# A change to a kernel

A Trainium2 kernel in raw Bass. Each change is traced through the code before it is run; then its result is given, and at the end why.

## The inputs

From the reference program:

~~~python
kernel_name = 'mk_gnn_preln_d4_gnn_r32_98f1df'
~~~

The reference program's inputs, by name, type and shape:

~~~text
x: float32 [50000, 64]
src: int32 [50000]
dst: int32 [50000]
edge_attr_64: float32 [50000, 64]
edge_weight: float32 [50000]
edge_weight1: float32 [50000, 1]
L0_gnn_W_f: float32 [192, 64]
L0_gnn_b_f: float32 [64]
L0_gnn_W_s: float32 [192, 64]
L0_gnn_b_s: float32 [64]
L1_gnn_W1: float32 [129, 64]
L1_gnn_b1: float32 [64]
L1_gnn_W2: float32 [64, 64]
L1_gnn_b2: float32 [64]
L2_gnn_W1l: float32 [64, 320]
L2_gnn_b1l: float32 [320]
L2_gnn_W1r: float32 [64, 320]
L2_gnn_b1r: float32 [320]
L2_gnn_att1: float32 [5, 64]
L2_gnn_bias1: float32 [64]
L2_gnn_W2l: float32 [64, 320]
L2_gnn_b2l: float32 [320]
L2_gnn_W2r: float32 [64, 320]
L2_gnn_b2r: float32 [320]
L2_gnn_att2: float32 [5, 64]
L2_gnn_bias2: float32 [64]
L2_gnn_Wfc: float32 [64, 64]
L2_gnn_bfc: float32 [64]
L3_gnn_W: float32 [64, 64]
L3_gnn_b: float32 [64]
L3_gnn_gamma: float32 [64]
L3_gnn_beta: float32 [64]
~~~

## The kernel

This version passes the check below. Parts that the changes do not touch are left out, as marked.

~~~python
from contextlib import ExitStack
import concourse.bass as bass
from concourse import mybir
F32 = mybir.dt.float32
BF16 = mybir.dt.bfloat16
I32 = mybir.dt.int32
ALU = mybir.AluOpType
ACT = mybir.ActivationFunctionType
AX = mybir.AxisListType
ds = bass.ds
P = 128
N = 50000
E = 50000
C = 64
# ... lines 15 to 19 left out
BLK = 4
PAIRS = TILES // (2 * BLK)
WIN = 2
NB = TILES // BLK
UN = 4
RINGS = 4
LEAD = 6
# ... lines 27 to 33 left out
MOVED = 128
# ... lines 35 to 67 left out
def loop(eng, n, body, peel=1):
# ... lines 69 to 72 left out
def need(eng, sem, count):
    if not (isinstance(count, int) and count <= 0):
        eng.wait_ge(sem, count)
# ... lines 76 to 166 left out
def setup(nc, io, S):
# ... lines 168 to 171 left out
    with Phase(nc) as ctx:
# ... lines 173 to 210 left out
        b0, cut, whole = sb("b0", [3, 2 * C]), sb("cut", [3, 3, 2 * C]), sb("whole", [3, 2 * C])
# ... lines 212 to 281 left out
        with nc.Block() as block:
# ... lines 283 to 475 left out
            def _(pe):
# ... lines 477 to 489 left out
                for c in range(4):
                    for n, row in enumerate((upto, hi, far_upto)):
                        mm = nc.tensor.matmul(turned_col[0:CT, n, c:c + 1], row[0:1, c * CT:(c + 1) * CT], ones[0:1, 0:1], start=True, stop=True)
                mm.then_inc(s_ends, 1)
# ... lines 494 to 496 left out
                for n, left in enumerate((None, wide_diff)):
                    for c in range(4):
                        mm = nc.tensor.matmul(counted[:, n, :], ones[0:CT, :] if left is None else left[:, c, :], passed[:, c, :],
                                              start=(c == 0), stop=(c == 3))
                mm.then_inc(s_ends, 1)
# ... lines 502 to 514 left out
        def sb(name, shape, deep=DEEP):
# ... lines 516 to 651 left out
def node_tables(nc, S):
# ... lines 653 to 655 left out
    with Phase(nc) as ctx:
# ... lines 657 to 659 left out
        def sb(n, shape, deep=DEEP):
            return [ctx.enter_context(nc.sbuf_tensor(f"{n}_{name}_{k}", shape, F32)) for k in range(deep)]
# ... lines 662 to 665 left out
        abp = [ctx.enter_context(nc.psum_tensor(f"abp_{name}_{b}", [P, 2, 4, 2 * C], F32)) for b in range(2)]
# ... lines 667 to 674 left out
        with nc.Block() as block:
# ... lines 676 to 742 left out
            def _(pe):
# ... lines 744 to 751 left out
                def multiply(g):
                    for b, (first, count) in enumerate(PARTS):
                        pe.wait_ge(n_hT, 2 * g + b + 1)
                        need(pe, n_ab, 2 * (g - 1) + b + 1)
                        for j in range(count):
                            for half in range(2):
                                mm = nc.tensor.matmul(abp[b][:, half, j, :], hT[g % TWO][SIDES[half], (first + j) * P:(first + j + 1) * P],
                                                      wab[SIDES[half], :], start=True, stop=True)
                        mm.then_inc(n_prod, 1)
                for g in range(G + 1):
                    if g < G:
                        turn(g)
                    if g >= 1:
                        multiply(g - 1)
# ... lines 766 to 773 left out
def blocks(eng, body, lead=LEAD, unroll=UN):
    for n in range(lead):
        body(n, n, 0)
    with eng.Fori(0, (NB - lead) // unroll) as i:
        for u in range(lead, lead + unroll):
            body(i * unroll + u, u, i)
def has(n, least):
    return not (isinstance(n, int) and n < least)
class NodeSums:
    def __init__(self, nc, S, ctx, name, width, on_act=BLK, picks_on_act=0, deep=RINGS):
        self.nc, self.S, self.width, self.on_act, self.picked_first, self.deep = nc, S, width, on_act, BLK - picks_on_act, deep
# ... lines 785 to 791 stand in the diff
        self.picked_too = ctx.sem(f"picked_too_{name}") if picks_on_act else None
    def hot(self, act, n, u):
        hot = self.hots[u % self.deep]
        need(act, self.summed, BLK * (n - self.deep + 1))
        for t in range(self.on_act):
            ins = self.nc.scalar.activation(hot[:, t, :], self.S["iota_n"][:, 0:P], ACT.Abs, scale=-1.0,
# ... lines 798 to 800 left out
        ours = hot[:, 0:self.on_act, :]
        self.nc.scalar.activation(ours, ours, ACT.Relu, scale=-1.0, bias=1.0).then_inc(self.hot_ready, 1)
    def match(self, dve, n, u):
        count = BLK - self.on_act
        need(dve, self.summed, BLK * (n - self.deep + 1))
        self.nc.vector.tensor_tensor(self.hots[u % self.deep][:, self.on_act:BLK, :], wide(self.S["iota_n"][:, 0:P], 1, count),
                                     wide(self.S["rel"][:, ds(n * BLK + self.on_act, count)], 2, P), ALU.is_equal).then_inc(self.matched, 1)
    def pick(self, dve, n, u, m):
        tiles = slice(0, self.picked_first)
        need(dve, self.summed, BLK * (n - 1))
        self.nc.vector.tensor_tensor(self.split[u % 2][:, tiles, :, :], wide(m[:, tiles, :], 2, WIN),
                                     wide(self.S["part_of"][:, ds(n * BLK, self.picked_first), :], 3, self.width), ALU.mult).then_inc(self.picked, 1)
    def pick_too(self, act, n, u, m):
        need(act, self.summed, BLK * (n - 1))
        for t in range(self.picked_first, BLK):
            for w in range(WIN):
                ins = self.nc.scalar.activation(self.split[u % 2][:, t, w, :], m[:, t, :], ACT.Copy, scale=self.S["part_of"][:, ds(n * BLK + t, 1), w])
        ins.then_inc(self.picked_too, 1)
    def multiply(self, pe, n, u):
# ... lines 820 to 847 stand in the diff
        self.table = table
        def sb(n, shape, count, dt=F32):
            return [ctx.enter_context(nc.sbuf_tensor(f"{n}_{name}_{k}", shape, dt)) for k in range(count)]
        self.near, self.relb, self.hotT = sb("near", [P, BLK, WIN, C], RINGS), sb("relb", [P, BLK * P], RINGS, BF16), sb("hotT", [P, WIN, BLK * P], 2)
        self.left, self.far = sb("left", [P, 1], RING, I32), sb("far", [P, 1], RING)
# ... lines 853 to 859 left out
    def turns(self, eng, body):
        n = eng.value_load(self.S["extra_n"][0:1, 1:2], min_val=1, max_val=EXTRA // RING)
        with eng.Fori(1, n + 1) as i:
# ... lines 863 to 869 left out
        def body(i):
            for k in range(RING):
                pool.wait_ge(self.left_ready[k], 2 * i)
                pool.wait_ge(self.rest_out[k], 16 * i)
                self.nc.gpsimd.tensor_tensor(self.spare[k][:, :], self.S["iota_p"][:, 0:1], self.S["iota_p"][:, 0:1], ALU.add).then_inc(self.asked[k], 1)
                self.nc.gpsimd.indirect_dma_start(out=self.rest[k], out_offset=None, in_=self.table[0:(TILES + 1) * P, :],
                                                  in_offset=bass.IndirectOffsetOnAxis(ap=self.left[k][:, 0:1], axis=0)).then_inc(self.rest_in[k], 16)
        self.turns(pool, body)
    def mask_rest(self, dve):
        def body(i):
            a = self.tiles(dve, i, 0, TILES - 1)
            for k in range(RING):
                self.nc.vector.tensor_copy(self.left[k][:, :], self.S["dst_i"][:, ds(a[k], 1)]).then_inc(self.left_ready[k], 1)
                self.nc.vector.tensor_scalar(self.far[k][:, :], self.S["ahead"][:, ds(a[k], 1)], float(WIN * P), None,
# ... lines 884 to 895 left out
        def body(i):
            a = self.tiles(sp, i, 1, TILES + EXTRA - 1)
            for k in range(RING):
                sp.wait_ge(self.masked[k], i)
                sp.dma_start(self.S["rest_d"][:, ds(a[k], 1), :].rearrange("p a c -> p (a c)"), self.rest[k]).then_inc(self.rest_out[k], 16)
            for k in range(RING):
                sp.wait_ge(self.rest_out[k], 16 * i + 16)
# ... lines 903 to 912 left out
    def load(self, sp, n, u):
# ... lines 914 to 919 left out
        for t in range(BLK):
            sp.dma_start(self.near[k][:, t, :, :], self.table[ds(first[t], WIN * P), :].rearrange("(p w) c -> p w c", w=WIN)).then_inc(self.near_in[k], 16)
# ... lines 922 to 925 left out
    def hot(self, dve, n, u, i):
        dve.wait_ge(self.relb_in[u % RINGS], 16 * (i + u // RINGS + 1))
        need(dve, self.z_used, n - 1)
        for w in range(WIN):
            ins = self.nc.vector.tensor_scalar(self.hotT[u % 2][:, w, :], self.relb[u % RINGS][:, :], self.S["iota_p"][:, w:w + 1], None, ALU.is_equal)
        ins.then_inc(self.hotT_ready, 1)
    def turn(self, pe, n, u, i, zTp, gathered, step=2, between=None):
# ... lines 933 to 936 left out
        for r in range(0, BLK, step):
# ... lines 938 to 941 left out
            for w in range(WIN):
                for t in range(r, r + step):
                    cols = slice(t * P, (t + 1) * P)
                    mm = self.nc.tensor.matmul(zTp[SIDES[1 - t % 2], cols], self.near[k][:, t, w, :], self.hotT[u % 2][:, w, cols], start=False,
                                               stop=(w == WIN - 1), skip_group_check=True)
        mm.then_inc(self.z_used, 1)
class NearTerms:
    def __init__(self, nc, S, ctx, name, source, dest, z, z_used, width):
        self.nc, self.S, self.z, self.z_used = nc, S, z, z_used
        self.source, self.dest = source, dest
        def sb(n, shape, count, dt=F32):
            return [ctx.enter_context(nc.sbuf_tensor(f"{n}_{name}_{k}", shape, dt)) for k in range(count)]
        self.near, self.relb, self.hotT = sb("near", [P, BLK, WIN, width], RINGS), sb("relb", [P, BLK * P], RINGS, BF16), sb("hotT", [P, WIN, BLK * P], 2)
# ... lines 955 to 971 left out
        def body(i):
            for k in range(RING):
                pool.wait_ge(self.left_ready[k], 4 * i)
                pool.wait_ge(self.far_out[k], 16 * i)
                self.nc.gpsimd.tensor_tensor(self.spare[k][:, :], self.S["iota_p"][:, 0:1], self.S["iota_p"][:, 0:1], ALU.add).then_inc(self.asked[k], 1)
                for rows, table, at in ((self.ours, self.source, self.from_i), (self.theirs, self.dest, self.to_i)):
                    self.nc.gpsimd.indirect_dma_start(out=rows[k], out_offset=None, in_=table[:, :],
                                                      in_offset=bass.IndirectOffsetOnAxis(ap=at[k][:, 0:1], axis=0)).then_inc(self.far_in[k], 16)
# ... lines 980 to 1007 left out
        def body(i):
            for k in range(RING):
                sp.wait_ge(self.joined[k], i)
                sp.dma_start(self.source[ds(i * (RING * P) + (TILES + 1 - RING + k) * P, P), :], self.ours[k]).then_inc(self.far_out[k], 16)
            for k in range(RING):
                sp.wait_ge(self.far_out[k], 16 * i + 16)
# ... lines 1014 to 1025 left out
    def load(self, sp, n, u):
# ... lines 1027 to 1032 left out
        for t in range(BLK):
            sp.dma_start(self.near[k][:, t, :, :], self.dest[ds(first[t], WIN * P), :].rearrange("(p w) c -> p w c", w=WIN)).then_inc(self.near_in[k], 16)
    def arrived(self, eng, u, i):
        eng.wait_ge(self.near_in[u % RINGS], 16 * BLK * (i + u // RINGS + 1))
    def hot(self, dve, n, u, i):
        dve.wait_ge(self.relb_in[u % RINGS], 16 * (i + u // RINGS + 1))
        need(dve, self.z_used, n - 1)
        for w in range(WIN):
            ins = self.nc.vector.tensor_scalar(self.hotT[u % 2][:, w, :], self.relb[u % RINGS][:, :], self.S["iota_p"][:, w:w + 1], None, ALU.is_equal)
        ins.then_inc(self.hotT_ready, 1)
def staggered(eng, lag, first, then, between=None):
    for n in range(LEAD):
# ... lines 1045 to 1047 left out
    with eng.Fori(0, (NB - LEAD) // UN) as i:
        for u in range(LEAD, LEAD + UN):
            first(i * UN + u, u)
            then(i * UN + u - lag, u - lag)
# ... lines 1052 to 1055 left out
def gated_edges(nc, io, S):
    h_d, m_rows, ident = S["h_d"], S["m_d"][:, 0:TILES * C].rearrange("p (b c) -> p b c", c=C), S["ident"]
    LAST_E = E - (NB - 1) * BLK * P
    with Phase(nc) as ctx:
# ... lines 1060 to 1062 left out
        def ring(n, shape, count=RINGS):
            return [ctx.enter_context(nc.sbuf_tensor(f"{n}_{name}_{k}", shape, F32)) for k in range(count)]
        def ps(n, shape, count=2):
            return [ctx.enter_context(nc.psum_tensor(f"{n}_{name}_{k}", shape, F32)) for k in range(count)]
# ... lines 1067 to 1070 left out
        sums = NodeSums(nc, S, ctx, name, C, on_act=2, deep=2)
# ... lines 1072 to 1077 left out
        near = NearRows(nc, S, ctx, name, h_d, z, z_used)
        with nc.Block() as block:
            @block.gpsimd
            def _(pool):
                near.fetch_rest(pool)
                near.gather(pool, gathered)
            @block.sync
            def _(sp):
                near.store_rest(sp)
                blocks(sp, lambda n, u, i: near.load(sp, n, u))
            @block.tensor
            def _(pe):
                def turn(n, u, i):
# ... lines 1091 to 1098 left out
                    near.turn(pe, n, u, i, zTp, gathered, BLK, turn_att)
                def project(n, u):
# ... lines 1101 to 1111 left out
                                         skip_group_check=True)
                    for t in range(BLK):
                        rows, q = slice(t % 2 * C, (t % 2 + 1) * C), t // 2
                        mm = nc.tensor.matmul(pre[k][:, t % 2, q, :], aT[k][rows, q * P:(q + 1) * P], S["w0a"][rows, :], start=False, stop=True,
                                              skip_group_check=True)
# ... lines 1117 to 1127 stand in the diff
                def store(n, u):
                    act.wait_ge(m_ready, n + 1)
                    act.dma_start(m_rows[:, ds(n * BLK, BLK), :], m[u % RINGS][:, :, :]).then_inc(m_out[u % RINGS], 16)
                def fetch(n, u):
                    k = u % RINGS
                    need(act, att_used, n - RINGS + 1)
                    if isinstance(n, int) and n == NB - 1:
# ... lines 1135 to 1146 left out
                def gates(n, u):
# ... lines 1148 to 1158 left out
                    act.wait_ge(f_step, 2 * n + 2)
                    for t in range(BLK):
                        nc.scalar.activation(sg[k][:, t, :], ef[k][:, t, :], ACT.Exp, scale=-1.0,
                                             bias=S["gate"][:, ds(n * BLK + t, 1)]).then_inc(sg_ready, 1)
                def body(n, u, i):
# ... lines 1164 to 1174 stand in the diff
                    fetch(n, n)
                for n in range(LEAD):
                    body(n, n, 0)
                with act.Fori(0, (NB - LEAD) // UN - 1) as i:
                    for u in range(LEAD, LEAD + UN):
# ... lines 1180 to 1188 stand in the diff
            @block.vector
            def _(dve):
                for k in range(RINGS):
                    ms = nc.vector.memset(att[k][:, :, :], 0.0)
                ms.then_inc(s_blank, 1)
                near.mask_rest(dve)
                def message(n, u):
                    k = u % 2
                    dve.wait_ge(sg_ready, (BLK + 1) * n + 1)
                    for half in range(2):
                        part = by_half(ln[k])[:, half]
                        nc.vector.scalar_tensor_tensor(out=part, in0=pre[k][:, half, 0:2, C:2 * C], scalar=0.0, in1=part,
                                                       op0=ALU.max, op1=ALU.add).then_inc(soft_ready, 1)
                    dve.wait_ge(sg_ready, (BLK + 1) * (n + 1))
                    dve.wait_ge(soft_ready, 2 * (n + 1))
                def finish_message(n, u, r):
                    need(dve, m_out[u % RINGS], 16 * r)
                    nc.vector.tensor_tensor(m[u % RINGS][:, :, :], ln[u % 2][:, :, :], sg[u % 2][:, :, :], ALU.mult).then_inc(m_ready, 1)
                def pick(n, u):
# ... lines 1208 to 1235 stand in the diff
    with Phase(nc) as ctx:
        name = "e1"
        def sem(n):
            return ctx.sem(f"{n}_{name}")
        def ring(n, shape, count=RINGS, dt=F32):
            return [ctx.enter_context(nc.sbuf_tensor(f"{n}_{name}_{k}", shape, dt)) for k in range(count)]
        def one(n, shape, dt=F32):
            return ring(n, shape, 1, dt)[0]
        def ps(n, shape, count=2):
            return [ctx.enter_context(nc.psum_tensor(f"{n}_{name}_{k}", shape, F32)) for k in range(count)]
# ... lines 1246 to 1248 left out
        sums = NodeSums(nc, S, ctx, name, C)
# ... lines 1250 to 1258 left out
        near = NearTerms(nc, S, ctx, name, h_d, S["g_d"], z, z_used, C)
        with nc.Block() as block:
            @block.gpsimd
            def _(pool):
                nc.gpsimd.iota(iota_hi[:, :], pattern=[[1, TILES]], base=-TILES // 2, channel_multiplier=0,
                               allow_small_or_imprecise_dtypes=True).then_inc(s_iota, 1)
                near.fetch_far(pool)
                near.gather(pool, gathered)
            @block.sync
            def _(sp):
                ew = io["edge_weight1"].rearrange("n a -> a n")
                ew_rows = ew[0, 0:(NB - 1) * BLK * P].rearrange("(n r h e) -> n r h e", r=2, h=2, e=P)
                def load(n, u):
                    k = u % RINGS
                    near.load(sp, n, u)
                    sp.dma_start(aux[k][:, :, :], ew_rows[ds(n, 1)].rearrange("n r h e -> (n h) r e")).then_inc(aux_in[k], 32)
                def load_last(n, u):
                    k, r0 = u % RINGS, n * BLK * P
                    near.load(sp, n, u)
                    sp.dma_start(aux[k][:, 0, :], io["edge_weight1"][r0:r0 + 2 * P, :].rearrange("(h e) a -> h (e a)", h=2)).then_inc(aux_in[k], 16)
                    sp.dma_start(aux[k][0:1, 1, 0:LAST_E - 2 * P], ew[:, r0 + 2 * P:E]).then_inc(aux_in[k], 16)
                near.store_far(sp)
                sp.wait_ge(s_blank, 1)
                for n in range(LEAD):
                    load(n, n)
                with sp.Fori(0, (NB - LEAD) // UN - 1) as i:
                    for u in range(LEAD, LEAD + UN):
                        load(i * UN + u, u)
                for n in range(NB - UN, NB):
                    (load if n < NB - 1 else load_last)(n, n)
            @block.tensor
            def _(pe):
                def turn(n, u, i):
# ... lines 1292 to 1299 left out
                    near.arrived(pe, u, i)
                    pe.wait_ge(near.hotT_ready, n + 1)
                    for q in range(2):
                        for w in range(WIN):
                            for t in (2 * q, 2 * q + 1):
                                mm = nc.tensor.matmul(up[SIDES[t % 2], q * P:(q + 1) * P], near.near[k][:, t, w, :],
                                                      near.hotT[u % 2][:, w, t * P:(t + 1) * P], start=False, stop=(w == WIN - 1), skip_group_check=True)
                    mm.then_inc(z_used, 1)
                def second(n, u):
# ... lines 1309 to 1312 left out
                    for q in range(2):
                        mm = nc.tensor.matmul(to[:, 2 * q:2 * q + 2, :].rearrange("p h c -> p (h c)"), uT[u % 2][:, q * P:(q + 1) * P], S["w1b"][:, :],
                                              start=False, stop=True, skip_group_check=True)
                    mm.then_inc(mp_ready, 1)
                def degrees(n, u):
                    pe.wait_ge(lo_hi, n + 1)
                    for t in range(BLK):
                        mm = nc.tensor.matmul(count[:, :], hot_lo[u % 2][:, t, :], hot_hi[u % 2][:, t, :],
                                              start=(isinstance(n, int) and n == 0 and t == 0), stop=False, skip_group_check=True)
                    mm.then_inc(counted, 1)
                def body(n, u, i):
                    turn(n, u, i)
                    if has(n, 1):
                        second(n - 1, u + 1)
                        degrees(n - 1, u + 1)
                    if has(n, 2):
                        sums.multiply(pe, n - 2, u + UN - 2)
                blocks(pe, body)
                second(NB - 1, NB - 1)
                degrees(NB - 1, NB - 1)
                for n in range(NB - 2, NB):
                    sums.multiply(pe, n, n)
# ... lines 1335 to 1338 left out
            def _(act):
                def store(n, u):
                    act.wait_ge(m_ready, n + 1)
                    act.dma_start(m_rows[:, ds(n * BLK, BLK), :], m[u % RINGS][:, :, :]).then_inc(m_out[u % RINGS], 16)
# ... lines 1343 to 1347 left out
                def body(n, u, i):
                    k = u % 2
                    if has(n, 1):
                        sums.hot(act, n - 1, u + UN - 1)
# ... lines 1352 to 1354 left out
                    if has(n, 1):
                        take(n - 1, u + UN - 1, i + (u - 1) // RINGS)
                    if has(n, 2):
                        store(n - 2, u + 2)
                blocks(act, body)
                sums.hot(act, NB - 1, NB - 1)
                take(NB - 1, NB - 1, (NB - 1) // RINGS)
                for n in range(NB - 2, NB):
                    store(n, n)
# ... lines 1364 to 1366 left out
            def _(dve):
# ... lines 1368 to 1384 left out
                near.join_far(dve)
# ... lines 1386 to 1389 left out
                        nc.vector.tensor_scalar(hot_lo[u % 2][:, t, :], iota_lo[:, :], lof[:, at], None, ALU.is_equal)
                        ins = nc.vector.tensor_scalar(hot_hi[u % 2][:, t, :], iota_hi[:, :], hif[:, at], None, ALU.is_equal)
                    ins.then_inc(lo_hi, 1)
                def message(n, u):
                    dve.wait_ge(m_ready, n + 1)
# ... lines 1395 to 1410 stand in the diff
                nc.vector.tensor_copy(S["deg_out"][:, :], count[:, :])
def copied_edges(nc, S):
    m_rows = S["m_d"][:, 0:TILES * C].rearrange("p (b c) -> p b c", c=C)
    with Phase(nc) as ctx:
        name = "e3"
        z = [ctx.enter_context(nc.sbuf_tensor(f"z_{name}_{k}", [P, BLK, C], F32)) for k in range(RINGS)]
        sums = NodeSums(nc, S, ctx, name, C)
        gathered, stored = ([ctx.sem(f"{n}_{name}_{k}") for k in range(RINGS)] for n in ("gathered", "stored"))
        s_clear = ctx.sem(f"s_clear_{name}")
        with nc.Block() as block:
# ... lines 1421 to 1432 left out
            def _(sp):
                def body(n, u, i):
                    k = u % RINGS
                    sp.wait_ge(gathered[k], 16 * BLK * (i + u // RINGS + 1))
                    sp.dma_start(m_rows[:, ds(n * BLK, BLK), :], z[k][:, :, :]).then_inc(stored[k], 16)
                blocks(sp, body)
# ... lines 1439 to 1441 left out
            def _(pe):
                def body(n, u, i):
                    sums.multiply(pe, n, u)
                blocks(pe, body)
            @block.vector
            def _(dve):
                nc.vector.memset(S["acc"][:, 0:(TILES + 1) * C], 0.0).then_inc(s_clear, 1)
                def pick(n, u, i):
                    dve.wait_ge(gathered[u % RINGS], 16 * BLK * (i + u // RINGS + 1))
                    sums.pick(dve, n, u, z[u % RINGS])
# ... lines 1452 to 1461 stand in the diff
                    sums.hot(act, n, u)
                blocks(act, body)
def extra_pass(nc, S, which):
    width = {2: AW, 3: C + H}.get(which, C)
    m_rows = S["m_d"][:, 0:TILES * width].rearrange("p (b c) -> p b c", c=width)
    sums_to = S["acc_h"][:, :, 0:width] if which in (2, 3) else S["acc3"]
    with Phase(nc) as ctx:
        name = f"r{which}"
        m = [ctx.enter_context(nc.sbuf_tensor(f"m_{name}_{k}", [P, width], F32)) for k in range(RING)]
        at = [ctx.enter_context(nc.sbuf_tensor(f"at_{name}_{k}", [P, 1], F32)) for k in range(RING)]
        hot = [ctx.enter_context(nc.sbuf_tensor(f"hot_{name}_{k}", [P, WIN * P], F32)) for k in range(RING)]
        part = [ctx.enter_context(nc.psum_tensor(f"part_{name}_{k}", [P, WIN, width], F32)) for k in range(RING)]
        m_in, at_ready, hot_ready, summed, added = (
            [ctx.sem(f"{n}_{name}_{k}") for k in range(RING)] for n in ("m_in", "at_ready", "hot_ready", "summed", "added"))
        def all_turns(eng, body):
            n = eng.value_load(S["extra_n"][0:1, 0:1], min_val=1, max_val=EXTRA // RING)
            with eng.Fori(1, n + 1) as i:
# ... lines 1479 to 1483 left out
        with nc.Block() as block:
            @block.sync
            def _(sp):
                for k in range(RING):
                    sp.sem_inc(summed[k], 1)
                def body(i):
                    a = load(sp, 0, i)
                    for k in range(RING):
                        sp.wait_ge(summed[k], i)
                        sp.dma_start(m[k][:, :], m_rows[:, ds(a[k], 1), :].rearrange("p a c -> p (a c)")).then_inc(m_in[k], 16)
                all_turns(sp, body)
            @block.tensor
            def _(pe):
                def body(i):
                    for k in range(RING):
                        pe.wait_ge(hot_ready[k], i)
                        pe.wait_ge(m_in[k], 16 * i)
                        pe.wait_ge(added[k], i)
                        for w in range(WIN):
                            mm = nc.tensor.matmul(part[k][:, w, :], hot[k][:, w * P:(w + 1) * P], m[k][:, :], start=True, stop=True)
                        mm.then_inc(summed[k], 1)
                all_turns(pe, body)
            @block.vector
            def _(dve):
                for k in range(RING):
                    dve.sem_inc(added[k], 1)
                def body(i):
# ... lines 1511 to 1514 left out
                    for k in range(RING):
                        dve.wait_ge(at_ready[k], i)
                        nc.vector.tensor_scalar(hot[k][:, :], S["iota_n"][:, :], at[k][:, 0:1], None, ALU.is_equal).then_inc(hot_ready[k], 1)
                    for k in range(RING):
                        dve.wait_ge(summed[k], i + 1)
                        if k > 0:
                            dve.wait_ge(added[k - 1], i + 1)
                        x = sums_to[:, ds(b[k], WIN), :]
                        nc.vector.tensor_tensor(x, x, part[k][:, :, :], ALU.add).then_inc(added[k], 1)
                    dve.wait_ge(added[RING - 1], i + 1)
                all_turns(dve, body)
class Scan:
    def __init__(self, nc, ctx, acc, g):
        R, W = SP_ROWS, SCAN_W
# ... lines 1529 to 1538 left out
    def load_logits(self, eng, al_d, to, part, side, t0, t1, sem):
        T, W = SCAN_T, SCAN_W
        for h in range(H):
            eng.dma_start(to[h * T + t0:h * T + t1, :],
                          al_d[part * 2 * H + AL_ROWS[side][h], t0 * W:t1 * W].rearrange("(t e) -> t e", e=W)).then_inc(sem, 16)
# ... lines 1544 to 1562 left out
def attention_logits(nc, S, g):
# ... lines 1564 to 1566 left out
    with Phase(nc) as ctx:
# ... lines 1568 to 1570 left out
        def sb(n, shape, count=2):
            return [ctx.enter_context(nc.sbuf_tensor(f"{n}_{name}_{k}", shape, F32)) for k in range(count)]
        z, zT, logit = sb("z", [P, BLK, P], RINGS), sb("zT", [P, BLK * P]), sb("logit", [P, BLK * P])
        leak = sb("leak", [P, NQ, BLK * P])
        zTp = [ctx.enter_context(nc.psum_tensor(f"zTp_{name}_{k}", [P, BLK * P], F32)) for k in range(2)]
        tp = [ctx.enter_context(nc.psum_tensor(f"tp_{name}_{q}", [P, BLK * P], F32)) for q in range(NQ)]
        alp = ctx.enter_context(nc.psum_tensor(f"alp_{name}", [P, BLK * P], F32))
# ... lines 1578 to 1580 left out
        near = NearRows(nc, S, ctx, name, table, z, z_used)
# ... lines 1582 to 1586 left out
        with nc.Block() as block:
# ... lines 1588 to 1592 left out
            def _(sp):
# ... lines 1594 to 1600 left out
                def store(n, u):
                    store_rows(n, u % 2)
# ... lines 1603 to 1617 left out
            def _(pe):
                def contract(n, k):
# ... lines 1620 to 1627 left out
                    for x, left, q, cols in ((0, acat[:, 4, :], 4, HALVES[0]), (1, acat[:, 4, :], 4, HALVES[1]),
                                             (2, acat[:, 3, :], 3, HALVES[0]), (3, alate[:, :], 3, HALVES[1])):
                        mm = nc.tensor.matmul(alp[strip(x), cols], left, leak[k][:, q, cols], start=False, stop=True, skip_group_check=True)
                    mm.then_inc(alp_ready, 1)
# ... lines 1632 to 1634 left out
                def project_whole(n, k):
                    pe.wait_ge(zT_ready, n + 1)
                    for q in range(3):
                        need(pe, leak_ready, (NQ + 2) * (n - 1) + q + 1)
                        for side, left in enumerate((wcat, wswap)):
                            mm = nc.tensor.matmul(by_side(tp[q])[:, side], left[:, q, :], by_side(zT[k])[:, side], start=True, stop=True)
                        mm.then_inc(t_ready, 1)
                def project_halves(n, k):
                    for q in range(2):
                        for side, left in enumerate((wcat, wswap)):
                            rows = SIDES[1 - side]
                            mm = nc.tensor.matmul(tp[3 + side][:, q * 2 * P:(q + 1) * 2 * P].rearrange("p (r e) -> p r e", e=P), left[rows, 3 + q, :],
                                                  by_side(zT[k])[rows, side], start=True, stop=True)
                            if q == 1:
                                mm.then_inc(t_ready, 1)
                def body(n, u, i):
                    turn(n, u, i)
                    if has(n, 1):
                        project_whole(n - 1, (u + 1) % 2)
                    if has(n, 2):
                        contract(n - 2, u % 2)
                    if has(n, 1):
                        project_halves(n - 1, (u + 1) % 2)
# ... lines 1658 to 1705 left out
                def body(n, u, i):
                    near.hot(dve, n, u, i)
                    if has(n, 1):
                        take_rows(n - 1, u - 1, i)
                    if isinstance(n, int):
                        scans.masks(dve, chain, n)
# ... lines 1712 to 1720 left out
def softmax_stats(nc, S, g):
# ... lines 1722 to 1725 left out
    with Phase(nc) as ctx:
# ... lines 1727 to 1741 left out
        with nc.Block() as block:
# ... lines 1743 to 1747 left out
            def _(pe):
                for turn, (held_f, held_b) in enumerate(((ppf, ppb), (pf, pb))):
# ... lines 1750 to 1756 left out
                    for n in range(2):
                        mm = nc.tensor.matmul(pcol[0:R, n:n + 1], row[0:1, n, :], ident[0:1, 0:1], start=True, stop=True)
                    mm.then_inc(s_q, 1)
# ... lines 1760 to 1843 left out
def attention_messages(nc, S, g):
    WIDTH = AW if g == 0 else C + H
    al, als, m_rows = S["al"], S["als"], S["m_d"][:, 0:TILES * WIDTH].rearrange("p (b c) -> p b c", c=WIDTH)
# ... lines 1847 to 1856 left out
    with Phase(nc) as ctx:
        name = f"m{g}"
        def sem(n):
            return ctx.sem(f"{n}_{name}")
        def ring(n, shape, count=RINGS):
            return [ctx.enter_context(nc.sbuf_tensor(f"{n}_{name}_{k}", shape, F32)) for k in range(count)]
# ... lines 1863 to 1869 stand in the diff
        def slot(u, q):
            return 2 if q else u % 2
        with nc.Block() as block:
            @block.sync
            def _(sp):
# ... lines 1875 to 1877 left out
                def store(n, u):
                    sp.wait_ge(m_ready, n + 1)
                    sp.wait_ge(als_in, n + 1)
                    sp.dma_start(m_rows[:, ds(n * BLK, BLK), :], m[u % RINGS][:, :, :]).then_inc(m_out[u % RINGS], 16)
                def body(n, u, i):
                    load(n, u)
                    if has(n, RINGS - 1):
                        store(n - RINGS + 1, u + UN - RINGS + 1)
                blocks(sp, body)
                for n in range(NB - RINGS + 1, NB):
                    store(n, n)
# ... lines 1889 to 1891 left out
            def _(pe):
                def project(n, u):
                    for q in range(2):
                        need(pe, weighted, 2 * n if q else 2 * n - 3)
                        for half in range(2):
                            rows = slice(half * C, (half + 1) * C)
                            mm = nc.tensor.matmul(xl[slot(u, q)][:, half, 0:HC], hs[u % RINGS][rows, q * P:(q + 1) * P], wl[rows, :], start=True, stop=True)
                        mm.then_inc(xl_ready, 1)
                def body(n, u, i):
                    pe.wait_ge(hs_in[u % RINGS], 16 * (i + u // RINGS + 1))
                    project(n, u)
                    if has(n, 2):
                        sums.multiply(pe, n - 2, u + UN - 2)
                blocks(pe, body)
                for n in range(NB - 2, NB):
                    sums.multiply(pe, n, n)
            @block.scalar
            def _(act):
                def pick(n, u):
                    act.wait_ge(m_ready, n + 1)
                    act.wait_ge(als_in, n + 1)
                    sums.pick_too(act, n, u, m[u % RINGS])
                def body(n, u, i):
                    if has(n, 2):
                        pick(n - 2, u + UN - 2)
                    sums.hot(act, n, u)
                    need(act, sums.picked, n - RINGS + 1)
                    need(act, m_out[u % RINGS], 16 * (i + u // RINGS))
                    nc.scalar.copy(m[u % RINGS][:, :, C:C + H], als[:, ds(n * BLK, BLK), :]).then_inc(als_in, 1)
                blocks(act, body)
                for n in range(NB - 2, NB):
                    pick(n, n)
            @block.vector
            def _(dve):
# ... lines 1926 to 1935 left out
                def pick(n, u):
                    dve.wait_ge(m_ready, n + 1)
                    dve.wait_ge(als_in, n + 1)
                    sums.pick(dve, n, u, m[u % RINGS])
                def body(n, u, i):
# ... lines 1941 to 1953 stand in the diff
                    for k in range(RINGS):
                        nc.gpsimd.memset(m[k][:, :, C + H:AW], 1.0)
                begin(nc.gpsimd, slice(HALF, TILES + 1), s_clear)
                def add_heads(n, u, r):
# ... lines 1958 to 1968 left out
                def body(n, u, i):
                    add_heads(n, u, i + u // RINGS)
                blocks(pool, body)
def attention_nodes(nc, S, g):
    UN, RINGS, LEAD = 8, 8, 10
# ... lines 1974 to 1979 left out
    with Phase(nc) as ctx:
# ... lines 1981 to 1985 left out
        def sb(n, shape, count=2):
            return [ctx.enter_context(nc.sbuf_tensor(f"{n}_{name}_{k}", shape, F32)) for k in range(count)]
# ... lines 1988 to 1990 left out
        both = ctx.enter_context(nc.psum_tensor(f"turned_{name}", [P, 2, 2 * P], F32))
        hTp, gTp = both[:, 0], both[:, 1]
        xl = [ctx.enter_context(nc.psum_tensor(f"xl_{name}_{t}", [P, 2, 512], F32)) for t in range(3)]
        fcp = ctx.enter_context(nc.psum_tensor(f"fcp_{name}", [P, BLK, C], F32))
# ... lines 1995 to 2004 left out
        with nc.Block() as block:
            @block.sync
            def _(sp):
                def store(n, u):
                    sp.wait_ge(g_ready, n + 1)
                    sp.dma_start(g_rows[ds(n, 1)].rearrange("g p b c -> (g p) b c"), gout[u % RINGS][:, :, :]).then_inc(g_out[u % RINGS], 16)
                def body(n, u, i):
# ... lines 2012 to 2017 left out
                    elif has(n, RINGS - 1):
                        store(n - RINGS + 1, u + UN - RINGS + 1)
                blocks(sp, body, LEAD, UN)
                if g == 0:
                    for n in range(NB - RINGS + 1, NB):
                        store(n, n)
# ... lines 2024 to 2026 left out
            def _(pe):
# ... lines 2028 to 2035 left out
                def project(n, u):
                    pe.wait_ge(hT_ready, n + 1)
                    for q in range(2):
                        need(pe, weighted, 2 * n if q else 2 * n - 3)
                        for half in range(2):
                            rows = slice(half * C, (half + 1) * C)
                            mm = nc.tensor.matmul(xl[slot(u, q)][:, half, 0:HC], hT[u % 2][rows, q * P:(q + 1) * P], wl[rows, :], start=True, stop=True)
                        mm.then_inc(xl_ready, 1)
# ... lines 2044 to 2049 left out
                def last_layer(n, k):
# ... lines 2051 to 2054 left out
                    for q in range(2):
                        mm = nc.tensor.matmul(fcp[:, 2 * q:2 * q + 2, :].rearrange("p t c -> p (t c)"), gT[k][:, q * P:(q + 1) * P], wfc[:, :],
                                              start=False, stop=True, skip_group_check=True)
                    mm.then_inc(fcp_ready, 1)
                def body(n, u, i):
                    turn(n, u, i)
                    if g == 1 and has(n, 3):
                        turn_back(n - 3, (u + 1) % 2)
                    if has(n, 1):
                        project(n - 1, u + 1)
                    if g == 1 and has(n, 3):
                        last_layer(n - 3, (u + 1) % 2)
# ... lines 2067 to 2091 left out
                def body(n, u, i):
                    take_h(n, u % 2)
                    if g == 1 and has(n, 3):
                        take_g(n - 3, (u + 1) % 2)
                    if g == 0 and has(n, 2):
                        finish_g(n - 2, u + UN - 2, i + (u - 2) // RINGS)
# ... lines 2098 to 2117 left out
                def body(n, u, i):
                    add_rest(n, u % 2)
                    add_halves(n, u % 2)
                    add_total(n, u % 2)
# ... lines 2122 to 2148 left out
                def body(n, u, i):
                    weigh(n, u)
                    if g == 1 and has(n, 2):
                        new_x(n - 2, u + UN - 2, i + (u - 2) // RINGS)
# ... lines 2153 to 2156 left out
def finish(nc, S, out):
    acc, acc3, deg_in, ident, x_d = S["acc"], S["acc3"], S["deg_in"], S["ident"], S["x_d"]
    wide3, bn = S["w3"], S["bn"]
    NB, W = PAIRS, 2 * BLK * C
# ... lines 2161 to 2164 left out
    with Phase(nc) as ctx:
# ... lines 2166 to 2175 left out
        sums, squares = one("sums", [P, NB]), one("squares", [P, NB])
# ... lines 2177 to 2194 left out
        def parts(n):
# ... lines 2196 to 2358 left out
~~~

## The check

Each version is built for the chip and then run in the instruction-level simulator with its race detector on. The run must end, and the outputs must be finite and agree with the reference within bounds. A version can fail by a data race, a semaphore race, a deadlock, NaN or inf, wrong values, a read of memory that it has not written, or a refusal by the build. The simulator fills memory that was never written with NaN and refuses most reads of bytes that still belong to an earlier tile.

## Change 1, to the kernel above

~~~diff
--- before.py
+++ after.py
@@ -785,7 +785,8 @@
         self.sums_to = S["acc3"] if width == C else S["acc_h"][:, :, 0:width]
         self.hots = [ctx.enter_context(nc.sbuf_tensor(f"hot_{name}_{k}", [P, BLK, P], F32)) for k in range(deep)]
         self.split = [ctx.enter_context(nc.sbuf_tensor(f"split_{name}_{k}", [P, BLK, WIN, width], F32)) for k in range(2)]
-        self.parts = [ctx.enter_context(nc.psum_tensor(f"part_{name}_{k}", [P, 2, WIN, MOVED], F32)) for k in range(2)]
+        self.whole = width == C
+        self.parts = [ctx.enter_context(nc.psum_tensor(f"part_{name}_{k}", [P, BLK, WIN, C] if self.whole else [P, 2, WIN, MOVED], F32)) for k in range(2)]
         self.apart, self.hot_ready, self.summed, self.added, self.picked = (
             ctx.sem(f"{n}_{name}") for n in ("apart", "hot_ready", "summed", "added", "picked"))
         self.matched = ctx.sem(f"matched_{name}") if on_act < BLK else None
@@ -820,28 +821,42 @@
         need(pe, self.hot_ready, n + 1)
         pe.wait_ge(self.picked, n + 1)
         for t in range(BLK):
-            if t % 2 == 0:
-                need(pe, self.added, BLK * (n - 1) + t + 2)
+            if self.whole:
+                part = self.parts[u % 2][:, t, :, :]
+                if t == 0:
+                    need(pe, self.added, BLK * (n - 1))
+            else:
+                part = self.parts[t // 2][:, t % 2, :, 0:self.width]
+                if t % 2 == 0:
+                    need(pe, self.added, BLK * (n - 1) + t + 2)
             if t == self.on_act:
                 need(pe, self.matched, n + 1)
             if t == self.picked_first:
                 pe.wait_ge(self.picked_too, n + 1)
-            mm = self.nc.tensor.matmul(self.parts[t // 2][:, t % 2, :, 0:self.width], self.hots[u % self.deep][:, t, :], self.split[u % 2][:, t, :, :],
+            mm = self.nc.tensor.matmul(part, self.hots[u % self.deep][:, t, :], self.split[u % 2][:, t, :, :],
                                        start=True, stop=True)
-            if t % 2:
+            if t % 2 and not self.whole:
                 mm.then_inc(self.summed, 2)
+        if self.whole:
+            mm.then_inc(self.summed, BLK)
     def windows(self, dve, n):
         return self.nc.values_load_multi_w_load_instructions(self.S["lo_i"][0:1, ds(n * BLK, BLK)], engines=(dve.engine,),
                                                              min_val=0, max_val=TILES - 1,
                                                              skip_runtime_bounds_check_because="setup clamps the node of an edge to N - 1 ahead of taking its tile")[1]
-    def add(self, dve, n, los):
+    def add(self, dve, n, u):
+        los = self.windows(dve, n)
         for t in range(BLK):
-            if t % 2 == 0:
-                dve.wait_ge(self.summed, BLK * n + t + 2)
+            if self.whole:
+                part = self.parts[u % 2][:, t, :, :]
+                if t == 0:
+                    dve.wait_ge(self.summed, BLK * (n + 1))
+            else:
+                part = self.parts[t // 2][:, t % 2, :, 0:self.width]
+                if t % 2 == 0:
+                    dve.wait_ge(self.summed, BLK * n + t + 2)
             need(dve, self.added, BLK * n + t)
-            part = self.parts[t // 2]
             x = self.sums_to[:, ds(los[t], WIN), :]
-            self.nc.vector.tensor_tensor(x, x, part[:, t % 2, :, 0:self.width], ALU.add).then_inc(self.added, 1)
+            self.nc.vector.tensor_tensor(x, x, part, ALU.add).then_inc(self.added, 1)
 class NearRows:
     def __init__(self, nc, S, ctx, name, table, z, z_used):
         self.nc, self.S, self.z, self.z_used = nc, S, z, z_used
@@ -1117,11 +1132,13 @@
                     mm.then_inc(pre_ready, 1)
                 def body(n, u, i):
                     turn(n, u, i)
-                    if has(n, 2):
-                        sums.multiply(pe, n - 2, u + UN - 2)
-                    project(n, u)
+                    if has(n, 1):
+                        project(n - 1, u + 1)
+                    if has(n, 3):
+                        sums.multiply(pe, n - 3, u + UN - 3)
                 blocks(pe, body)
-                for n in range(NB - 2, NB):
+                project(NB - 1, 1)
+                for n in range(NB - 3, NB):
                     sums.multiply(pe, n, n)
             @block.scalar
             def _(act):
@@ -1164,11 +1181,11 @@
                     if not (isinstance(n, int) and n + 3 >= NB):
                         fetch(n + 3, u + 3)
                     copies(n, u)
-                    if has(n, 1):
-                        gates(n - 1, u + 1)
-                        sums.hot(act, n - 1, u + UN - 1)
-                    if has(n, 3):
-                        store(n - 3, u + 1)
+                    if has(n, 2):
+                        gates(n - 2, u)
+                        sums.hot(act, n - 2, u + UN - 2)
+                    if has(n, 4):
+                        store(n - 4, u)
                 nc.scalar.preload_act_table_set("natural_log_exp_and_others")
                 act.wait_ge(s_blank, 1)
                 for n in range(3):
@@ -1180,9 +1197,10 @@
                         body(i * UN + u, u, i)
                 for n in range(NB - UN, NB):
                     body(n, n, 0)
-                gates(NB - 1, NB - 1)
-                sums.hot(act, NB - 1, NB - 1)
-                for n in range(NB - 3, NB):
+                for n in range(NB - 2, NB):
+                    gates(n, n)
+                    sums.hot(act, n, n)
+                for n in range(NB - 4, NB):
                     store(n, n)
                 for k in range(RINGS):
                     act.wait_ge(m_out[k], 16 * len(range(k, NB, RINGS)))
@@ -1208,28 +1226,33 @@
                     dve.wait_ge(m_ready, n + 1)
                     sums.pick(dve, n, u, m[u % RINGS])
                 def body(n, u, i):
-                    near.hot(dve, n, u, i)
+                    if has(n, 3):
+                        message(n - 3, u + 1)
+                        finish_message(n - 3, u + UN - 3, i + (u - 3) // RINGS)
+                    if has(n, 2):
+                        sums.match(dve, n - 2, u + UN - 2)
+                    if has(n, 3):
+                        pick(n - 3, u + UN - 3)
+                    if not (isinstance(n, int) and n + 1 >= NB):
+                        near.hot(dve, n + 1, u + 1, i)
                     if has(n, 4):
-                        sums.add(dve, n - 4, sums.windows(dve, n - 4))
-                    if has(n, 2):
-                        message(n - 2, u)
-                        finish_message(n - 2, u + UN - 2, i + (u - 2) // RINGS)
-                    if has(n, 1):
-                        sums.match(dve, n - 1, u + UN - 1)
-                    if has(n, 2):
-                        pick(n - 2, u + UN - 2)
-                blocks(dve, body)
-                sums.add(dve, NB - 4, sums.windows(dve, NB - 4))
-                message(NB - 2, 0)
-                finish_message(NB - 2, NB - 2, (NB - 2) // RINGS)
+                        sums.add(dve, n - 4, u)
+                near.hot(dve, 0, 0, 0)
+                for n in range(LEAD):
+                    body(n, n, 0)
+                with dve.Fori(0, (NB - LEAD) // UN - 1) as i:
+                    for u in range(LEAD, LEAD + UN):
+                        body(i * UN + u, u, i)
+                for n in range(NB - UN, NB):
+                    body(n, n, 0)
+                sums.match(dve, NB - 2, NB - 2)
                 sums.match(dve, NB - 1, NB - 1)
-                pick(NB - 2, NB - 2)
-                sums.add(dve, NB - 3, sums.windows(dve, NB - 3))
-                message(NB - 1, 1)
-                finish_message(NB - 1, NB - 1, (NB - 1) // RINGS)
-                pick(NB - 1, NB - 1)
-                for n in range(NB - 2, NB):
-                    sums.add(dve, n, sums.windows(dve, n))
+                for n in range(NB - 3, NB):
+                    message(n, n)
+                    finish_message(n, n, n // RINGS)
+                    pick(n, n)
+                    sums.add(dve, n - 1, n - 1)
+                sums.add(dve, NB - 1, NB - 1)
 def plain_edges(nc, io, S):
     h_d, m_rows, ident = S["h_d"], S["m_d"][:, 0:TILES * C].rearrange("p (b c) -> p b c", c=C), S["ident"]
     LAST_E = E - (NB - 1) * BLK * P
@@ -1395,16 +1418,15 @@
                     sums.pick(dve, n, u, m[u % RINGS])
                 def body(n, u, i):
                     near.hot(dve, n, u, i)
-                    los = sums.windows(dve, n - 3) if has(n, 3) else None
                     digits(n, u)
                     if has(n, 3):
-                        sums.add(dve, n - 3, los)
+                        sums.add(dve, n - 3, u + 1)
                     if has(n, 1):
                         message(n - 1, u + UN - 1)
                 blocks(dve, body)
                 message(NB - 1, NB - 1)
                 for n in range(NB - 3, NB):
-                    sums.add(dve, n, sums.windows(dve, n))
+                    sums.add(dve, n, n)
                 dve.wait_ge(counted, NB)
                 nc.vector.memset(hot_lo[0][:, 0, :], 0.0).then_inc(s_zero, 1)
                 dve.wait_ge(counted, NB + 1)
@@ -1452,10 +1474,10 @@
                 def body(n, u, i):
                     pick(n, u, i)
                     if has(n, 1):
-                        sums.add(dve, n - 1, sums.windows(dve, n - 1))
+                        sums.add(dve, n - 1, u + 1)
                 dve.wait_ge(s_clear, 1)
                 blocks(dve, body)
-                sums.add(dve, NB - 1, sums.windows(dve, NB - 1))
+                sums.add(dve, NB - 1, NB - 1)
             @block.scalar
             def _(act):
                 def body(n, u, i):
@@ -1863,7 +1885,7 @@
         hs, m = ring("hs", [P, 2 * P]), ring("m", [P, BLK, WIDTH])
         prod, half_sum = ring("prod", [P, BLK, HC], 2), ring("half_sum", [P, BLK, 2, C], 2)
         xl = [ctx.enter_context(nc.psum_tensor(f"xl_{name}_{t}", [P, 2, 512], F32)) for t in range(3)]
-        sums = NodeSums(nc, S, ctx, name, WIDTH, picks_on_act=1)
+        sums = NodeSums(nc, S, ctx, name, WIDTH, picks_on_act=2)
         hs_in, m_out = ([sem(f"{n}_{k}_") for k in range(RINGS)] for n in ("hs_in", "m_out"))
         xl_ready, weighted, step, als_in, m_ready, s_clear = (
             sem(n) for n in ("xl_ready", "weighted", "step", "als_in", "m_ready", "s_clear"))
@@ -1941,13 +1963,12 @@
                     if has(n, 2):
                         pick(n - 2, u + UN - 2)
                     weigh(n, u)
-                    if has(n, 3):
-                        sums.add(dve, n - 3, sums.windows(dve, n - 3))
+                    if has(n, 2):
+                        sums.add(dve, n - 2, u)
                 blocks(dve, body)
                 for n in range(NB - 2, NB):
                     pick(n, n)
-                    sums.add(dve, n - 1, sums.windows(dve, n - 1))
-                sums.add(dve, NB - 1, sums.windows(dve, NB - 1))
+                    sums.add(dve, n, n)
             @block.gpsimd
             def _(pool):
                 if g == 0:
~~~

### Trace

1. Hunks in order.
- NodeSums init: for width C, `parts` becomes two tensors `[P, BLK, WIN, C]`; otherwise they stay `[P, 2, WIN, MOVED]`.
- `multiply` and `add`: in the whole form, block n uses `parts[u % 2]`, with one `added` wait in `multiply`, one `summed` wait and one `summed` increment of BLK. `add` takes `u` and loads its own windows.
- gated PE: order is `turn(n)`, `project(n-1)`, `multiply(n-3)`, with new tails.
- gated ACT: `gates` and `hot` move to n-2 and `store` to n-4; tails change.
- gated DVE: body reordered to message(n-3), match(n-2), pick(n-3), near.hot(n+1), add(n-4). It gets a peeled loop and a new tail.
- plain and copied: only the `add` arguments.
- attention messages: `picks_on_act=2`, and `add` at n-2.

2. PSUM size. 4·2·64 = 512 fp32 is 2 KiB, one bank; the old 2·2·128 was also 512. Two banks before, two after. Each output is 128 columns at offset 128t, inside the bank.

3. Do four `start=True` matmuls in one bank destroy each other? The Trainium skill's PSUM page says `first_mm` clears has_written bits over the bank and not data. No group here accumulates past its single matmul, so tiles 0 to 2 keep their values.

4. Bank reuse in the whole form. `multiply(n)` waits `added >= 4(n-1)`, so blocks 0..n-2 have been read out; the last owner of `parts[n % 2]` is n-2. `add(n)` waits `summed >= 4(n+1)`, which the last matmul of block n supplies; the TensorE page states that matmuls complete in program order. At n=0 and n=1 the first wait is skipped and the banks are unused. At n=2 it asks for 4, block 0. PE then writes one bank while DVE reads the other, so no collision.

5. Parity of `u`. Gated `add(n-4, u)`: same residue mod 4. Gated `multiply(n-3, u+UN-3)`: u+1, same parity as n-3. Plain `add(n-3, u+1)` and copied `add(n-1, u+1)`: odd shift both ways. All select the bank that `multiply` selected.

6. Gated steady state, DVE body n. `message(n-3)` needs gates(n-3), issued in ACT body n-1. `match(n-2)` has `need(dve, self.summed, BLK * (n - self.deep + 1))`, and the phase builds `NodeSums(..., on_act=2, deep=2)`. With block n-2 it asks 4(n-3), so blocks up to n-4 must be multiplied. `multiply(n-4)` sits in PE body n-1 and waits `picked >= n-3`, given by pick(n-4) in DVE body n-1. It also waits for hot(n-4) and match(n-4), both two bodies back, and `added >= 4(n-5)`, given by add(n-6). All precede. For n=6: match(4) wants 12, multiply(2) wants pick(2), issued in body 5. The steady state moves on.

7. `near.hot(n+1)` waits `z_used >= n`, i.e. turn(n-1); turn(n-1) needs near.hot(n-1) from body n-2. The ring count `i + (u+1)//RINGS + 1` equals (n+1)//4 + 1. For u=7, i=0: block 8 has count 3. Correct. The last trip n=NB-1 skips it, and near.hot(NB-1) was issued in body NB-2.

8. Is there trouble in the gated DVE tail? TILES is in left-out lines, so the counts are kept in NB; E=50000 suggests NB=98, used as the example. The final body, n=97, issues message(94), match(95), pick(94), add(93). So after the bodies, picks 0..94 are issued and `picked` reaches 95.

9. The tail then opens with `sums.match(dve, NB - 2, NB - 2)`: block 96 asks `summed >= 4·95 = 380`, blocks up to 94. `multiply(94)` is in PE body 97 and needs `picked >= 95`, which holds. This one passes.

10. Next is `sums.match(dve, NB - 1, NB - 1)`: block 97 asks `summed >= 4·(97-2+1) = 384`, so block 95 must be multiplied. `multiply(95)` is the first in PE's tail `for n in range(NB - 3, NB)`, and begins with `pe.wait_ge(self.picked, n + 1)`, 96. Only pick(95) can bring `picked` to 96, and the tail places it in the loop after this match: `for n in range(NB - 3, NB): message ... pick(n, n)`.

11. Could another engine supply either count? `picked` is incremented only in `pick`, whose callers are on DVE; `picked_too` is absent here since `picks_on_act=0`. `summed` is incremented only by `multiply` on PE. DVE's queue is in order, so the stalled wait stops pick(95). With 96 unmet, PE cannot raise `summed` from 380. The cycle is DVE match(97) → PE multiply(95) → DVE pick(95), behind match(97). With generic NB the numbers are 4(NB-2) against picked NB-2, the same cycle.

12. Did the removed tail have this? It issued match(NB-1) after its last body, which then held pick(n-2) and so had issued pick(NB-3). The new body ends at pick(NB-4), one fewer, so the old order did not close the cycle.

13. ACT tail: hot(97) asks the same 384 and stops too, as a consequence.

14. Other phases. Plain and copied: only bank choice changes, covered in steps 4 and 5. Attention: `picked_first` = 2, so DVE picks tiles 0..1 and ACT 2..3; `multiply` waits `picked_too` at t==2, before tile 2. `add(n-2)` follows pick(n-2) in the same DVE body; `multiply(n-2)` needs that pick and ACT's pick, both issued without waiting on this add. No fault there.

15. Weighing. The one fault is the DVE tail of gated_edges: it depends on no timing and comes up on every schedule, after all the steady blocks run cleanly. No race or wrong value appears ahead of it in the printed lines. The forecast is a hang with DVE waiting on `summed` and PE waiting on `picked`.

Verdict before the run: it deadlocks (chance of passing: 3 in 100).

### Result

The version deadlocked.

~~~text
DeadlockException: Deadlock detected!
simulate(): machine quiescent with 43 timeline(s) still parked — deadlock:
  core 0 I-3689: parked on SemWait { wait: SyncWait { sync_type: semaphore, id: 127, ant_name: Some("soft_ready_e0"), wait_mode: sem_ge_imm, wait_value: Some(192), wait_reg: None }, receive_overhead_ns: 29 }
  core 0 I-4316: parked on SemWait { wait: SyncWait { sync_type: semaphore, id: 122, ant_name: Some("pre_ready_e0"), wait_mode: sem_ge_imm, wait_value: Some(98), wait_reg: None }, receive_overhead_ns: 4 }
  core 0 I-5208: parked on SemWait { wait: SyncWait { sync_type: semaphore, id: 102, ant_name: Some("summed_e0"), wait_mode: sem_ge_imm, wait_value: Some(384), wait_reg: None }, receive_overhead_ns: 7 }
[cut]
~~~

## Trying a fix

Step 10 found it: `summed_e0` 384 is `match(NB - 1)` at NB=98. `soft_ready_e0` 192 is likely PE's `project(NB - 1, 1)` awaiting message(95), also behind that match; `pre_ready_e0` 98 awaits that project. The list is cut. Message(95) and pick(95) must precede the match.

~~~diff
--- before.py
+++ after.py
@@ -1247,9 +1247,10 @@
                     body(n, n, 0)
                 sums.match(dve, NB - 2, NB - 2)
-                sums.match(dve, NB - 1, NB - 1)
                 for n in range(NB - 3, NB):
                     message(n, n)
                     finish_message(n, n, n // RINGS)
                     pick(n, n)
+                    if n == NB - 3:
+                        sums.match(dve, NB - 1, NB - 1)
                     sums.add(dve, n - 1, n - 1)
                 sums.add(dve, NB - 1, NB - 1)
~~~

Message(95) brings `soft_ready` to 192 and pick(95) brings `picked` to 96, both ahead of the match that asks `summed` 384. Multiply(95) needs only match(95) and add(93) besides, both issued in body 97. Match(97) still precedes add(97), and every count keeps its total. No buffer is added. The remaining risk is a hazard in left-out lines or a later phase that the hang hid; the printed counts there hold. Chance of passing: 88 in 100.

The patched version passed the check.

The pass confirms that moving `match(NB - 1)` behind block 95's message and pick cures the hang; no chip ran it. It does not confirm the guess about `project`'s left-out wait, nor prove other hunks singly. The forecast's "needs only match(95) and add(93) besides" is false: `multiply` also waits `hot_ready`, and `project(NB - 1, 1)` precedes it. Given up is the match's place ahead of message(95).

## Why change 1 failed

The deciding rule comes from the code: a wait must not stand, on its own queue, ahead of work that it depends on, directly or through another engine. Before the change, body 97 held both `message(n - 2, u)` and `pick(n - 2, u + UN - 2)`, so block 95's message, as well as its pick, was issued before match(97). A chip would hang too: the Trainium skill's tensor page calls the vector queue strict FIFO.

The trace in hindsight. Steps 10 and 11 decided it.

Step 15, "PE waiting on `picked`": the message has no such wait among the printed ones. PE is likely parked earlier, in project(97), which the tail places before multiply(95). Step 11's cycle exists in the code but is likely not the first reached. Step 10's "begins with" is inexact: `multiply` opens with `need(pe, self.hot_ready, n + 1)`, which hot(95) of ACT body 97 meets, and the `picked` wait comes second.

Step 13, "hot(97) asks the same 384 and stops too": likely false. `gates(n, n)` precedes `sums.hot(act, n, n)`, and ACT is likely held in gates(97), wanting project(97).

Step 1, "plain and copied: only the `add` arguments", and step 14, "only bank choice changes", are false. The plain hunk also removes `los = sums.windows(dve, n - 3) if has(n, 3) else None` from ahead of `digits(n, u)`, so that the windows are loaded after it, inside `add`. In both phases the counts of `summed` and PE's waits on `added` also go by whole blocks, which step 4 covers. None of this bears on the deadlock.

The waits of project, and those of gates apart from `f_step`, are left out. NB = 98, a guess in step 8, is borne out by the message. The patched version's pass is consistent with steps 3 to 7 and 14.

To carry over. When a software pipeline's lag grows, rewalk the drained tail with the last block numbers: each wait must come after all work of its own queue that must be done before the wait can be met. Here match(97) waits for block 95, so pick(95), and likely message(95), must come first. Include what every instruction ahead of the awaited one on the other queue needs.
